# A change to a kernel

A Trainium2 kernel in raw Bass. Each change is traced through the code before it is run; then its result is given, and at the end why.

## The inputs

From the reference program:

~~~python
kernel_name = 'mk_perceiver_d1_seqx_r8_4521a3'
~~~

The reference program's inputs, by name, type and shape:

~~~text
x: float32 [1, 128, 512]
ctx_4096: float32 [1, 2048, 512]
L0_xattn_Wq: float32 [512, 4096]
L0_xattn_Wk: float32 [512, 1024]
L0_xattn_Wv: float32 [512, 1024]
L0_xattn_Wo: float32 [4096, 512]
L0_xattn_q_norm_w: float32 [128]
L0_xattn_k_norm_w: float32 [128]
L0_attn_in_proj_w: float32 [10304, 512]
L0_attn_conv_weight: float32 [6144, 4]
L0_attn_conv_bias: float32 [6144]
L0_attn_dt_bias: float32 [64]
L0_attn_A_log: float32 [64]
L0_attn_D: float32 [64]
L0_attn_norm_weight: float32 [4096]
L0_attn_out_proj_w: float32 [512, 4096]
L0_ffn_weight: float32 [512, 512]
L0_ffn_bias: float32 [512]
L0_ffn_lora_A: float32 [3, 16, 512]
L0_ffn_lora_B: float32 [3, 512, 16]
L0_ffn_lora_start_indices: int32 [4]
~~~

## The kernel

This version passes the check below. Parts that the changes do not touch are left out, as marked.

~~~python
from contextlib import ExitStack
import numpy as np
import concourse.bass as bass
from concourse import mybir
F32 = mybir.dt.float32
F32R = mybir.dt.float32r
I32 = mybir.dt.int32
ALU = mybir.AluOpType
ACT = mybir.ActivationFunctionType
AX = mybir.AxisListType
P = 128
Q = 128
CTX = 2048
KV = CTX + Q
DM = 512
DC = DM // P
HD = 128
HEADS, GROUPS = 32, 8
HPG = HEADS // GROUPS
TILES = KV // P
CHUNK = 512
CHUNKS = CTX // CHUNK
PARTS = CHUNKS + 1
SCORE_BANKS = 5
KT_BATCH = 4
KT_BATCHES = -(-TILES // KT_BATCH)
KN_SLOTS = 2 * KT_BATCH
RMS_EPS = 1e-6
MH, MP, MN, MG = 64, 64, 128, 8
MI = MH * MP
GW = MI // MG
GH = MH // MG
CONV = MI + 2 * MG * MN
TAPS = 4
XBC_TILES = CONV // P
X_TILES = MI // P
BLK = 512
XBC_BLKS, GATE_BLKS = CONV // BLK, MI // BLK
TPB = BLK // P
LN_EPS = 1e-5
ADAPTERS, RANK = 3, 16
AR = ADAPTERS * RANK
def perceiver_program(nc, x, ctx_t, wq, wkv, wo, q_norm, k_norm, w_xbc, w_gate, w_dt, conv_w, conv_b,
                      dt_bias, a_log, d_skip, norm_w, w_out, ffn_w, ffn_b, lora_a, lora_b, starts, picks, out):
    st = ExitStack()
    with st:
        def sem(name):
            return st.enter_context(nc.semaphore(name))
        def sb(name, shape, dt=F32):
            return st.enter_context(nc.sbuf_tensor(name, shape, dt))
        ident = sb("ident", [P, P])
        res = sb("res", [P, DM])
# ... lines 53 to 58 left out
        qkw = sb("qkw", [P, 4])
        bank = [st.enter_context(nc.psum_tensor(f"bank{n}", [P, 512], F32)) for n in range(8)]
        at = ExitStack()
        def asb(name, shape, dt=F32):
            return at.enter_context(nc.sbuf_tensor(name, shape, dt))
        kv_hi = asb("kv_hi", [P, DC, KV], F32R)
        kv_lo = asb("kv_lo", [P, DC, KV], F32R)
        kt_hi = asb("kt_hi", [P, KV], F32R)
        kt_lo = asb("kt_lo", [P, KV], F32R)
        v_hi = asb("v_hi", [P, TILES, HD], F32R)
        v_lo = asb("v_lo", [P, TILES, HD], F32R)
        probs = asb("probs", [P, HPG, KV])
        wkv_raw = asb("wkv_raw", [P, DC, 2 * HD])
        wkv_hi = asb("wkv_hi", [P, DC, 2 * HD], F32R)
        wkv_lo = asb("wkv_lo", [P, DC, 2 * HD], F32R)
        wx_raw = asb("wx_raw", [P, 4, DM])
        wx_hi = asb("wx_hi", [P, 4, DM], F32R)
        wx_lo = asb("wx_lo", [P, 4, DM], F32R)
        qt_hi = asb("qt_hi", [P, HPG * Q], F32R)
        qt_lo = asb("qt_lo", [P, HPG * Q], F32R)
        q_raw = asb("q_raw", [P, HPG, HD])
        q_tmp = asb("q_tmp", [P, HPG, HD])
        pt_hi = [asb(f"pt_hi{n}", [P, HPG * Q], F32R) for n in range(2)]
        pt_lo = [asb(f"pt_lo{n}", [P, HPG * Q], F32R) for n in range(2)]
        o_hi = asb("o_hi", [P, HPG * Q], F32R)
        o_lo = asb("o_lo", [P, HPG * Q], F32R)
        kn = asb("kn", [P, KN_SLOTS, HD])
# ... lines 86 to 92 left out
        part_max = asb("part_max", [P, HPG, PARTS])
        neg_max = asb("neg_max", [P, HPG])
        part_sum = asb("part_sum", [P, HPG, PARTS])
        row_sum = asb("row_sum", [P, HPG])
        inv_sum = asb("inv_sum", [P, HPG])
# ... lines 98 to 110 left out
        after = sb("after", [P, P])
# ... lines 112 to 141 left out
        wkv_in = sem("wkv_in")
# ... lines 143 to 152 left out
        wkv_hi_ok = sem("wkv_hi_ok")
# ... lines 154 to 156 left out
        last_scores = sem("last_scores")
        scores = sem("scores")
        part_max_ok = sem("part_max_ok")
        max_ok = sem("max_ok")
        exp_ok = sem("exp_ok")
# ... lines 162 to 164 left out
        q_raw_ok = sem("q_raw_ok")
# ... lines 166 to 170 left out
        qt_ok = sem("qt_ok")
        qt_hi_ok = sem("qt_hi_ok")
        qt_lo_ok = sem("qt_lo_ok")
        kv_done = sem("kv_done")
        k_ms_ok = sem("k_ms_ok")
        k_rs_ok = sem("k_rs_ok")
        kn_ok = sem("kn_ok")
        v_hi_ok = sem("v_hi_ok")
        v_lo_ok = sem("v_lo_ok")
        k_tp = sem("k_tp")
        kt_hi_ok = sem("kt_hi_ok")
        kt_lo_ok = sem("kt_lo_ok")
        p_tp = sem("p_tp")
        pt_hi_ok = sem("pt_hi_ok")
        pt_lo_ok = sem("pt_lo_ok")
        pv_done = sem("pv_done")
        o_hi_ok = sem("o_hi_ok")
        o_lo_ok = sem("o_lo_ok")
        wo_done = sem("wo_done")
        res_ok = sem("res_ok")
# ... lines 191 to 231 left out
        LOOPED = GROUPS - 1
        SMALL2, FFN_LOADS = 7, 6
        N_BLKS = XBC_BLKS + GATE_BLKS
        W_OUT_AT = N_BLKS % 8
        N_SC = HPG * CHUNKS
        N_EX = HPG * PARTS
        PIECE = 512
        block = st.enter_context(nc.Block())
        def kv_bank(j):
            return bank[2 + j % 3]
        def batch_tiles(b):
            return range(KT_BATCH * b, min(KT_BATCH * b + KT_BATCH, TILES))
        @block.sync
        def _(sp):
            sp.dma_start(res[:, :], x).then_inc(x_in, 16)
            sp.dma_start(qkw[:, 0:1], q_norm).then_inc(small_in, 16)
            sp.dma_start(qkw[:, 1:2], k_norm).then_inc(small_in, 16)
            sp.dma_start(wkv_raw[:, :, :], wkv[0]).then_inc(wkv_in, 16)
            for n in range(CHUNKS):
                sp.dma_start(probs[:, :, n * CHUNK:(n + 1) * CHUNK], ctx_t[:, :, n * CHUNK:(n + 1) * CHUNK])\
# ... lines 252 to 254 left out
            def load_next_projections(i):
                sp.wait_ge(wkv_ok, i + 1)
                sp.dma_start(wkv_raw[:, :, :], wkv[bass.ds(i + 1, 1)].rearrange("g p c n -> p (g c) n")).then_inc(wkv_in, 16)
                sp.wait_ge(wx_ok, i * 2 + 1)
                sp.dma_start(wx_raw[:, :, :], wq[bass.ds(i + 1, 1)].rearrange("g p c n -> p (g c) n")).then_inc(wx_in, 16)
                sp.wait_ge(wx_ok, i * 2 + 2)
                sp.dma_start(wx_raw[:, :, :], wo[bass.ds(i, 1)].rearrange("g p c n -> p (g c) n")).then_inc(wx_in, 16)
# ... lines 262 to 289 left out
        def _(pool):
            steps = [0]
            def link(ins):
                steps[0] += 1
                ins.then_inc(pool_step, 1)
                pool.wait_ge(pool_step, steps[0])
# ... lines 296 to 303 left out
            def layernorm_root(n):
                pool.wait_ge(ln_var, n)
                nc.gpsimd.tensor_tensor(rstd[:, :], mv[:, 1:2], neghalf[:, 0:1], ALU.pow).then_inc(ln_rs, 1)
            def weights_lo(hi_ready, count, raw, hi, lo, done, cols):
                pool.wait_ge(hi_ready, count)
                r, h, l = (t[:, :, :].rearrange("p c n -> p (c n)") for t in (raw, hi, lo))
                for at_ in range(0, cols, PIECE):
                    s = slice(at_, at_ + PIECE)
                    last = nc.gpsimd.tensor_tensor(l[:, s], r[:, s], h[:, s], ALU.subtract)
                last.then_inc(done, 1)
            def key_root(p, j):
                pool.wait_ge(k_ms_ok, p * TILES + (j + 1))
                nc.gpsimd.tensor_tensor(k_rs[:, j:j + 1], k_ms[:, j:j + 1], rms_eps[:, 0:1], ALU.add).then_inc(k_rs_ok, 1)
                pool.wait_ge(k_rs_ok, p * (2 * TILES) + (2 * j + 1))
                nc.gpsimd.tensor_tensor(k_rs[:, j:j + 1], k_rs[:, j:j + 1], neghalf[:, 0:1], ALU.pow).then_inc(k_rs_ok, 1)
            def query_root(p):
                pool.wait_ge(q_ms_ok, p + 1)
                nc.gpsimd.tensor_tensor(q_rs[:, :], q_ms[:, :], inv_hd[:, :], ALU.mult).then_inc(q_rs_ok, 1)
                pool.wait_ge(q_rs_ok, p * 3 + 1)
                nc.gpsimd.tensor_tensor(q_rs[:, :], q_rs[:, :], rms_eps[:, :], ALU.add).then_inc(q_rs_ok, 1)
                pool.wait_ge(q_rs_ok, p * 3 + 2)
                nc.gpsimd.tensor_tensor(q_rs[:, :], q_rs[:, :], neghalf[:, 0:HPG], ALU.pow).then_inc(q_rs_ok, 1)
# ... lines 326 to 332 left out
            def group(i, more):
                if more:
                    weights_lo(wx_hi_ok, i * 2 + 2, wx_raw, wx_hi, wx_lo, wx_ok, 4 * DM)
                    weights_lo(wkv_hi_ok, i + 2, wkv_raw, wkv_hi, wkv_lo, wkv_ok, DC * 2 * HD)
                    for j in range(TILES):
                        key_root(i + 1, j)
                        if j == 3:
                            query_root(i + 1)
                        if j in (7, 9, 11, 13):
                            k = (j - 7) // 2
                            pool.wait_ge(wx_hi_ok, i * 2 + 3)
                            part = nc.gpsimd.tensor_tensor(wx_lo[:, k, :], wx_raw[:, k, :], wx_hi[:, k, :], ALU.subtract)
                            if k == 3:
                                part.then_inc(wx_ok, 1)
                else:
                    weights_lo(wx_hi_ok, i * 2 + 2, wx_raw, wx_hi, wx_lo, wx_ok, 4 * DM)
# ... lines 349 to 383 left out
        def _(act):
            def hi_part(dst, src, done):
                nc.scalar.activation(dst, src, ACT.Copy).then_inc(done, 1)
            def key_squares(p, j):
                act.wait_ge(kv_done, p * TILES + (j + 1))
                if not (isinstance(p, int) and j == 0):
                    act.wait_ge(k_ms_ok, p * TILES + j)
                nc.scalar.activation(junk[:, :], kv_bank(j)[:, 0:HD], ACT.Square, scale=HD ** -0.5,
                                     accum_out=k_ms[:, j:j + 1]).then_inc(k_ms_ok, 1)
            def values_hi(j):
                hi_part(v_hi[:, j, :], kv_bank(j)[:, HD:2 * HD], v_hi_ok)
            def keys_hi(p, b):
                t = batch_tiles(b)
                act.wait_ge(k_tp, p * KT_BATCHES + (b + 1))
                hi_part(kt_hi[:, t.start * P:t.stop * P], bank[5][:, 0:len(t) * P], kt_hi_ok)
            def queries_raw(p):
                act.wait_ge(q_done, p + 1)
                nc.scalar.activation(q_raw[:, :, :].rearrange("p h d -> p (h d)"), bank[6][:, :], ACT.Copy)\
                    .then_inc(q_raw_ok, 1)
            def queries_hi(p):
                act.wait_ge(qt_ok, p + 1)
                hi_part(qt_hi[:, :], q_tmp[:, :, :].rearrange("p h d -> p (h d)"), qt_hi_ok)
            def exps_hi(i, j):
                act.wait_ge(p_tp, i * TILES + (j + 1))
                if j >= 2:
                    act.wait_ge(pv_done, i * TILES + (j - 1))
                hi_part(pt_hi[j % 2][:, :], bank[(j + 1) % 2][:, :], pt_hi_ok)
            act.wait_ge(ctx_in[0], 16)
            hi_part(kv_hi[:, :, 0:CHUNK], probs[:, :, 0:CHUNK], ctx_hi_ok)
            act.wait_ge(ln_tp, 1)
# ... lines 414 to 428 left out
            def group(i, more):
                for h in range(HPG):
                    act.wait_ge(max_ok, i * HPG + (h + 1))
                    for c in range(PARTS):
                        if c < CHUNKS:
                            src, dst = bank[(CHUNKS * h + c) % SCORE_BANKS][:, :], probs[:, h, c * CHUNK:(c + 1) * CHUNK]
                        else:
                            src, dst = bank[5][:, h * P:(h + 1) * P], probs[:, h, CTX:KV]
                        nc.scalar.activation(dst, src, ACT.Exp, bias=neg_max[:, h:h + 1],
                                             accum_out=part_sum[:, h, c:c + 1]).then_inc(exp_ok, 1)
                if more:
                    queries_raw(i + 1)
                exps_hi(i, 0)
                for j in range(TILES):
                    if j + 1 < TILES:
                        exps_hi(i, j + 1)
                    if j + 1 == TILES:
                        act.wait_ge(pv_done, i * TILES + TILES)
                        hi_part(o_hi[:, :], bank[6][:, :], o_hi_ok)
                    if more:
                        key_squares(i + 1, j)
                        act.wait_ge(pv_done, i * TILES + (j + 1))
                        values_hi(j)
                        if j == 8:
                            queries_hi(i + 1)
                        if j >= 6 and (j - 6) % KT_BATCH == 0 and j < 15:
                            keys_hi(i + 1, (j - 6) // KT_BATCH)
                if more:
                    keys_hi(i + 1, 3)
                    keys_hi(i + 1, 4)
# ... lines 459 to 461 left out
            act.wait_ge(ln_tp, 2)
            nc.scalar.activation(xnt[:, :, :].rearrange("p c n -> p (c n)"), bank[0][:, :], ACT.Copy).then_inc(xnt_ok, 1)
            act.wait_ge(small2_in, 16 * SMALL2)
            nc.scalar.activation(neg_a[:, :], alog[:, :], ACT.Exp).then_inc(sp_act, 1)
# ... lines 466 to 469 left out
            def last_tap(n):
                act.wait_ge(blk_done, n + 1)
                if n >= 2:
                    act.wait_ge(conv_ok, n - 1)
                for t in range(TPB):
                    k = TPB * n + t
                    last = nc.scalar.activation(cacc[n % 2][:, t, :], bank[2 + n % 2][:, t * P:(t + 1) * P], ACT.Identity,
                                                scale=cw[:, k, TAPS - 1:TAPS], bias=cb[:, k:k + 1])
                last.then_inc(tap0_ok, 1)
            def conv_silu(n):
                act.wait_ge(taps_ok, n + 1)
                if n < GATE_BLKS:
                    if n >= 2:
                        act.wait_ge(x_tp, n - 1)
                    dst = xc_t[n % 2][:, :, :]
                else:
                    dst = bc_t[:, TPB * (n - GATE_BLKS):TPB * (n - GATE_BLKS + 1), :]
                nc.scalar.activation(dst, cacc[n % 2][:, :, :], ACT.Silu).then_inc(conv_ok, 1)
            def x_back(n):
                act.wait_ge(x_tp, n + 1)
                nc.scalar.activation(xs[:, n * BLK:(n + 1) * BLK], bank[4 + n % 2][:, :], ACT.Copy).then_inc(xs_ok, 1)
# ... lines 491 to 525 left out
        def _(dve):
            steps = [0]
            def link(ins):
                steps[0] += 1
                ins.then_inc(dve_step, 1)
                dve.wait_ge(dve_step, steps[0])
            def lo_part(dst, src, hi, done):
                nc.vector.tensor_tensor(dst, src, hi, ALU.subtract).then_inc(done, 1)
            def layernorm(n):
                link(nc.vector.bn_stats(stats[:, :], res[:, :]))
                link(nc.vector.bn_aggr(mv[:, :], stats[:, :]))
                nc.vector.tensor_scalar(mv[:, 1:2], mv[:, 1:2], LN_EPS, None, ALU.add).then_inc(ln_var, 1)
                dve.wait_ge(ln_rs, n)
                nc.vector.tensor_scalar(xn[:, :], res[:, :], mv[:, 0:1], rstd[:, 0:1], ALU.subtract, ALU.mult)\
                    .then_inc(ln_out, 1)
            def weights_hi(raw, hi, done):
                nc.vector.tensor_copy(hi[:, :, :], raw[:, :, :]).then_inc(done, 1)
            def keys_normed(p, j):
                dve.wait_ge(k_rs_ok, p * (2 * TILES) + (2 * j + 2))
                if j >= KN_SLOTS:
                    dve.wait_ge(k_tp, p * KT_BATCHES + (j // KT_BATCH - 1))
                nc.vector.tensor_scalar(kn[:, j % KN_SLOTS, :], kv_bank(j)[:, 0:HD], k_rs[:, j:j + 1], None, ALU.mult)\
                    .then_inc(kn_ok, 1)
            def values_lo(p, j):
                dve.wait_ge(v_hi_ok, p * TILES + (j + 1))
                lo_part(v_lo[:, j, :], kv_bank(j)[:, HD:2 * HD], v_hi[:, j, :], v_lo_ok)
            def keys_lo(p, b):
                t = batch_tiles(b)
                s = slice(t.start * P, t.stop * P)
                dve.wait_ge(kt_hi_ok, p * KT_BATCHES + (b + 1))
                lo_part(kt_lo[:, s], bank[5][:, 0:len(t) * P], kt_hi[:, s], kt_lo_ok)
            def queries_squares(p):
                dve.wait_ge(q_raw_ok, p + 1)
                nc.vector.tensor_tensor(q_tmp[:, :, :], q_raw[:, :, :], q_raw[:, :, :], ALU.mult).then_inc(q_sq_ok, 1)
                dve.wait_ge(q_sq_ok, p + 1)
                nc.vector.tensor_reduce(q_ms[:, :], q_tmp[:, :, :], AX.X, ALU.add).then_inc(q_ms_ok, 1)
            def queries_normed(p):
                dve.wait_ge(q_rs_ok, p * 3 + 3)
                nc.vector.tensor_tensor(q_tmp[:, :, :], q_raw[:, :, :], q_rs[:, :].unsqueeze(2).broadcast_to([P, HPG, HD]),
                                        ALU.mult).then_inc(qn_ok, 1)
            def queries_weighted(p):
                dve.wait_ge(q_tp, p + 1)
                nc.vector.tensor_scalar(q_tmp[:, :, :].rearrange("p h d -> p (h d)"), bank[7][:, :], qkw[:, 2:3], None,
                                        ALU.mult).then_inc(qt_ok, 1)
            def queries_lo(p):
                dve.wait_ge(qt_hi_ok, p + 1)
                lo_part(qt_lo[:, :], q_tmp[:, :, :].rearrange("p h d -> p (h d)"), qt_hi[:, :], qt_lo_ok)
            def exps_lo(i, j):
                dve.wait_ge(pt_hi_ok, i * TILES + (j + 1))
                lo_part(pt_lo[j % 2][:, :], bank[(j + 1) % 2][:, :], pt_hi[j % 2][:, :], pt_lo_ok)
            dve.sem_inc(res_ok, 1)
            dve.wait_ge(x_in, 16)
            dve.wait_ge(const_ok, 5)
            layernorm(1)
            dve.wait_ge(small_in, 32)
            link(nc.vector.tensor_scalar(qkw[:, 2:3], qkw[:, 0:1], qkw[:, 1:2], float(HD) ** -0.5, ALU.mult, ALU.mult))
            dve.wait_ge(wkv_in, 16)
            weights_hi(wkv_raw, wkv_hi, wkv_hi_ok)
            dve.wait_ge(xt_hi_ok, 1)
# ... lines 585 to 606 left out
            keys_normed(0, TILES - 1)
            keys_lo(0, 3)
            keys_lo(0, 4)
            def group(i, more):
                if more:
                    dve.wait_ge(wx_in, i * 32 + 32)
                    dve.wait_ge(q_done, i + 1)
                    dve.wait_ge(wo_done, i * HPG + 1)
                    weights_hi(wx_raw, wx_hi, wx_hi_ok)
                    dve.wait_ge(wkv_in, i * 16 + 32)
                    dve.wait_ge(kv_done, i * TILES + TILES)
                    weights_hi(wkv_raw, wkv_hi, wkv_hi_ok)
                dve.wait_ge(last_scores, i + 1)
                nc.vector.tensor_reduce(part_max[:, :, CHUNKS], bank[5][:, :].rearrange("p (h n) -> p h n", h=HPG),
                                        AX.X, ALU.max).then_inc(part_max_ok, 1)
                for h in range(HPG):
                    for c in range(CHUNKS):
                        n = CHUNKS * h + c
                        dve.wait_ge(scores, i * N_SC + (n + 1))
                        nc.vector.tensor_reduce(part_max[:, h, c:c + 1], bank[n % SCORE_BANKS][:, :], AX.X, ALU.max)\
                            .then_inc(part_max_ok, 1)
                    dve.wait_ge(part_max_ok, i * (N_SC + 1) + (CHUNKS * (h + 1) + 1))
                    nc.vector.tensor_reduce(neg_max[:, h:h + 1], part_max[:, h, :], AX.X, ALU.max, negate=True)\
                        .then_inc(max_ok, 1)
                exps_lo(i, 0)
                for j in range(TILES):
                    if j + 1 < TILES:
                        exps_lo(i, j + 1)
                    if j == 1:
                        dve.wait_ge(exp_ok, i * N_EX + N_EX)
                        nc.vector.tensor_reduce(row_sum[:, :], part_sum[:, :, :], AX.X, ALU.add).then_inc(sum_ok, 1)
                        dve.wait_ge(sum_ok, i + 1)
                        nc.vector.reciprocal(inv_sum[:, :], row_sum[:, :]).then_inc(inv_ok, 1)
                    if more and j >= 1:
                        keys_normed(i + 1, j - 1)
                    if j + 1 == TILES:
                        dve.wait_ge(o_hi_ok, i + 1)
                        lo_part(o_lo[:, :], bank[6][:, :], o_hi[:, :], o_lo_ok)
                    if more:
                        values_lo(i + 1, j)
                        if j == 2:
                            queries_squares(i + 1)
                        if j == 4:
                            queries_normed(i + 1)
                        if j == 7:
                            queries_weighted(i + 1)
                        if j == 9:
                            queries_lo(i + 1)
                        if j >= 6 and (j - 6) % KT_BATCH == 0 and j < 15:
                            keys_lo(i + 1, (j - 6) // KT_BATCH)
                    if j == 6:
                        if more:
                            dve.wait_ge(q_done, i + 2)
                            dve.wait_ge(wx_in, i * 32 + 48)
                        else:
                            dve.wait_ge(wo_done, i * HPG + 1)
                            dve.wait_ge(wx_in, i * 32 + 32)
                        weights_hi(wx_raw, wx_hi, wx_hi_ok)
                if more:
                    keys_normed(i + 1, TILES - 1)
                    keys_lo(i + 1, 3)
                for h in range(HPG):
                    dve.wait_ge(wo_done, i * HPG + (h + 2))
                    dve.wait_ge(res_ok, i * HPG + (h + 1))
                    if h == 0:
                        dve.wait_ge(inv_ok, i + 1)
                    nc.vector.scalar_tensor_tensor(out=res[:, :], in0=bank[7 - h % 2][:, :], scalar=inv_sum[:, h:h + 1],
                                                   in1=res[:, :], op0=ALU.mult, op1=ALU.add).then_inc(res_ok, 1)
                if more:
                    keys_lo(i + 1, 4)
            with dve.Fori(0, LOOPED) as i:
                group(i, True)
            group(LOOPED, False)
            dve.wait_ge(res_ok, HPG * GROUPS + 1)
            layernorm(2)
            dve.wait_ge(small2_in, 16 * SMALL2)
            dve.wait_ge(dt_done, 1)
            X, NA, E, U, L, T = (sp_t[:, k, :] for k in range(6))
# ... lines 685 to 722 left out
            def segments(g):
                if g >= 2:
                    dve.wait_ge(seg_done, 2 * (g - 1))
                nc.vector.tensor_tensor(seg[g % 2][:, :, :], a_dt[:, g * GH:(g + 1) * GH].unsqueeze(2).broadcast_to([P, GH, P]),
                                        after[:, :].unsqueeze(1).broadcast_to([P, GH, P]), ALU.mult).then_inc(seg_ok, 1)
# ... lines 728 to 766 left out
        def _(pe):
            def split_product(dst, a_hi, a_lo, b_hi, b_lo, start, stop):
                nc.tensor.matmul(dst, a_hi, b_hi, start=start, stop=False)
                nc.tensor.matmul(dst, a_hi, b_lo, start=False, stop=False)
                return nc.tensor.matmul(dst, a_lo, b_hi, start=False, stop=stop)
            def rows_transposed(n):
                pe.wait_ge(ln_out, n)
                for c in range(DC):
                    last = nc.tensor.transpose(bank[0][:, c * P:(c + 1) * P], xn[:, c * P:(c + 1) * P], ident[:, :])
                last.then_inc(ln_tp, 1)
            def queries():
                for c in range(DC):
                    last = split_product(bank[6][:, :], kv_hi[:, c, CTX:KV], kv_lo[:, c, CTX:KV], wx_hi[:, c, :], wx_lo[:, c, :],
                                         c == 0, c == DC - 1)
                last.then_inc(q_done, 1)
            def queries_transposed(p):
                pe.wait_ge(qn_ok, p + 1)
                for h in range(HPG):
                    last = nc.tensor.transpose(bank[7][:, h * P:(h + 1) * P], q_tmp[:, h, :], ident[:, :])
                last.then_inc(q_tp, 1)
            def keys_values(p, j):
                if j >= 3:
                    pe.wait_ge(v_lo_ok, p * TILES + (j - 2))
                    pe.wait_ge(kn_ok, p * TILES + (j - 2))
                t = slice(j * P, (j + 1) * P)
                for c in range(DC):
                    last = split_product(kv_bank(j)[:, 0:2 * HD], kv_hi[:, c, t], kv_lo[:, c, t], wkv_hi[:, c, :], wkv_lo[:, c, :],
                                         c == 0, c == DC - 1)
                last.then_inc(kv_done, 1)
            def keys_transposed(p, b):
                t = batch_tiles(b)
                pe.wait_ge(kn_ok, p * TILES + t.stop)
                if b >= 1:
                    pe.wait_ge(kt_lo_ok, p * KT_BATCHES + b)
                for k, j in enumerate(t):
                    last = nc.tensor.transpose(bank[5][:, k * P:(k + 1) * P], kn[:, j % KN_SLOTS, :], ident[:, :])
                last.then_inc(k_tp, 1)
            pe.sem_inc(wo_done, 1)
            pe.wait_ge(const_ok, 5)
# ... lines 806 to 821 left out
                    keys_transposed(0, (j - 6) // KT_BATCH)
            keys_transposed(0, 3)
            keys_transposed(0, 4)
            def group(i, more):
                def exps_transposed(j):
                    if j == 0:
                        pe.wait_ge(exp_ok, i * N_EX + (3 * PARTS + 1))
                    elif j == 1:
                        pe.wait_ge(exp_ok, i * N_EX + N_EX)
                    if j >= 2:
                        pe.wait_ge(pt_lo_ok, i * TILES + (j - 1))
                    for h in range(HPG):
                        last = nc.tensor.transpose(bank[(j + 1) % 2][:, h * P:(h + 1) * P], probs[:, h, j * P:(j + 1) * P],
                                                   ident[:, :])
                    last.then_inc(p_tp, 1)
                pe.wait_ge(qt_lo_ok, i + 1)
                pe.wait_ge(kt_lo_ok, i * KT_BATCHES + KT_BATCHES)
                for h in range(HPG):
                    s = slice(h * P, (h + 1) * P)
                    last = split_product(bank[5][:, s], qt_hi[:, s], qt_lo[:, s], kt_hi[:, CTX:KV], kt_lo[:, CTX:KV], True, True)
                last.then_inc(last_scores, 1)
                pe.wait_ge(v_lo_ok, i * TILES + TILES)
                for h in range(HPG):
                    s = slice(h * P, (h + 1) * P)
                    for c in range(CHUNKS):
                        n = CHUNKS * h + c
                        if n >= SCORE_BANKS:
                            m = n - SCORE_BANKS
                            pe.wait_ge(exp_ok, i * N_EX + (m // CHUNKS * PARTS + m % CHUNKS + 1))
                        k = slice(c * CHUNK, (c + 1) * CHUNK)
                        split_product(bank[n % SCORE_BANKS][:, :], qt_hi[:, s], qt_lo[:, s], kt_hi[:, k], kt_lo[:, k], True, True)\
                            .then_inc(scores, 1)
                if more:
                    pe.wait_ge(res_ok, i * HPG + 1)
                    pe.wait_ge(wx_ok, i * 2 + 2)
                    queries()
                    pe.wait_ge(wkv_ok, i + 2)
                    pe.wait_ge(exp_ok, i * N_EX + (3 * PARTS + 1))
                    keys_values(i + 1, 0)
                exps_transposed(0)
                exps_transposed(1)
                for j in range(TILES):
                    if 1 <= j < TILES - 1:
                        exps_transposed(j + 1)
                    if more and j in (6, 10, 14):
                        keys_transposed(i + 1, (j - 6) // KT_BATCH)
                    if more and j == 6:
                        queries_transposed(i + 1)
                    pe.wait_ge(pt_lo_ok, i * TILES + (j + 1))
                    if j == 0 and more:
                        pe.wait_ge(q_raw_ok, i + 2)
                    if j == 0 and not more:
                        pe.wait_ge(res_ok, i * HPG + 1)
                    split_product(bank[6][:, :], v_hi[:, j, :], v_lo[:, j, :], pt_hi[j % 2][:, :], pt_lo[j % 2][:, :],
                                  j == 0, j == TILES - 1).then_inc(pv_done, 1)
                    if more and j < TILES - 2:
                        keys_values(i + 1, j + 1)
                if more:
                    keys_values(i + 1, TILES - 1)
                    keys_transposed(i + 1, 3)
                pe.wait_ge(wx_ok, i * 2 + (3 if more else 2))
                pe.wait_ge(o_lo_ok, i + 1)
                if more:
                    pe.wait_ge(qt_ok, i + 2)
                for h in range(HPG):
                    s = slice(h * P, (h + 1) * P)
                    if h >= 2:
                        pe.wait_ge(res_ok, i * HPG + h)
                    split_product(bank[7 - h % 2][:, :], o_hi[:, s], o_lo[:, s], wx_hi[:, h, :], wx_lo[:, h, :], True, True)\
                        .then_inc(wo_done, 1)
                if more:
                    keys_transposed(i + 1, 4)
            with pe.Fori(0, LOOPED) as i:
                group(i, True)
            group(LOOPED, False)
            def product(dst, lhs, rhs):
                for c in range(DC):
                    last = nc.tensor.matmul(dst, lhs(c), rhs(c), start=c == 0, stop=c == DC - 1)
                return last
# ... lines 901 to 904 left out
            def x_transposed(n):
                pe.wait_ge(conv_ok, n + 1)
                if n >= 2:
                    pe.wait_ge(xs_ok, n - 1)
                for t in range(TPB):
                    last = nc.tensor.transpose(bank[4 + n % 2][:, t * P:(t + 1) * P], xc_t[n % 2][:, t, :], ident[:, :])
                last.then_inc(x_tp, 1)
# ... lines 912 to 984 left out
def kernel(**inputs):
    from concourse import bacc
    from concourse.bass_utils import run_bass_kernel_spmd
    def a(name):
        return np.asarray(inputs[name])
    def chunks(m):
        return np.ascontiguousarray(m.reshape(-1, P, m.shape[1]).transpose(1, 0, 2))
    def column_blocks(m, width):
        return np.ascontiguousarray(m.reshape(m.shape[0] // P, P, -1, width).transpose(2, 1, 0, 3))
# ... lines 994 to 1022 left out
    for name, v in arrays.items():
        given[f"in_{name}"] = np.ascontiguousarray(v)
        args.append(nc.dram_tensor(f"in_{name}", v.shape, mybir.dt.from_np(v.dtype), kind="ExternalInput").ap())
    args.append(nc.dram_tensor("layer_out", (Q, DM), F32, kind="ExternalOutput").ap())
# ... lines 1027 to 1030 left out
~~~

## The check

Each version is built for the chip and then run in the instruction-level simulator with its race detector on. The run must end, and the outputs must be finite and agree with the reference within bounds. A version can fail by a data race, a semaphore race, a deadlock, NaN or inf, wrong values, a read of memory that it has not written, or a refusal by the build. The simulator fills memory that was never written with NaN and refuses most reads of bytes that still belong to an earlier tile. The race detector takes semaphore waits and drains, with what follows from them, as order. Queue order serves between TensorE's matmuls and transposes, except in the row-tile case below; on another engine it does not order a compute instruction's write after an earlier compute instruction's read, whatever the distance. It also counts as data races, when nothing orders them, two engines on one PSUM bank and 32-partition quadrant, reads included; two matmuls from different row tiles of one tiling mode into one bank and quadrant; and two Pool instructions in which different Q7 cores both read or both write the same 16 partitions, the cores being counted from each operand's start partition. A wait on an engine's compute instruction covers its earlier compute instructions. Most reads of SBUF or PSUM bytes last written under another tensor's name are refused, padding included.

## Change 1, to the kernel above

~~~diff
--- before.py
+++ after.py
@@ -21,7 +21,7 @@
 CHUNK = 512
 CHUNKS = CTX // CHUNK
 PARTS = CHUNKS + 1
-SCORE_BANKS = 5
+SCORE_BANKS = 7
 KT_BATCH = 4
 KT_BATCHES = -(-TILES // KT_BATCH)
 KN_SLOTS = 2 * KT_BATCH
@@ -237,8 +237,15 @@
         N_EX = HPG * PARTS
         PIECE = 512
         block = st.enter_context(nc.Block())
+        q_bank, out_bank, key_bank = bank[2], bank[6], bank[7]
+        def exp_bank(j):
+            return bank[j % 2]
         def kv_bank(j):
-            return bank[2 + j % 3]
+            return bank[3 + j % 3]
+        def wo_bank(h):
+            return bank[5 + h % 2]
+        def exps_before(n):
+            return n // CHUNKS * PARTS + n % CHUNKS + 1
         def batch_tiles(b):
             return range(KT_BATCH * b, min(KT_BATCH * b + KT_BATCH, TILES))
         @block.sync
@@ -336,7 +343,7 @@
                     weights_lo(wkv_hi_ok, i + 2, wkv_raw, wkv_hi, wkv_lo, wkv_ok, DC * 2 * HD)
                     for j in range(TILES):
                         key_root(i + 1, j)
-                        if j == 3:
+                        if j == 2:
                             query_root(i + 1)
                         if j in (7, 9, 11, 13):
                             k = (j - 7) // 2
@@ -395,10 +402,10 @@
             def keys_hi(p, b):
                 t = batch_tiles(b)
                 act.wait_ge(k_tp, p * KT_BATCHES + (b + 1))
-                hi_part(kt_hi[:, t.start * P:t.stop * P], bank[5][:, 0:len(t) * P], kt_hi_ok)
+                hi_part(kt_hi[:, t.start * P:t.stop * P], key_bank[:, 0:len(t) * P], kt_hi_ok)
             def queries_raw(p):
                 act.wait_ge(q_done, p + 1)
-                nc.scalar.activation(q_raw[:, :, :].rearrange("p h d -> p (h d)"), bank[6][:, :], ACT.Copy)\
+                nc.scalar.activation(q_raw[:, :, :].rearrange("p h d -> p (h d)"), q_bank[:, :], ACT.Copy)\
                     .then_inc(q_raw_ok, 1)
             def queries_hi(p):
                 act.wait_ge(qt_ok, p + 1)
@@ -407,7 +414,7 @@
                 act.wait_ge(p_tp, i * TILES + (j + 1))
                 if j >= 2:
                     act.wait_ge(pv_done, i * TILES + (j - 1))
-                hi_part(pt_hi[j % 2][:, :], bank[(j + 1) % 2][:, :], pt_hi_ok)
+                hi_part(pt_hi[j % 2][:, :], exp_bank(j)[:, :], pt_hi_ok)
             act.wait_ge(ctx_in[0], 16)
             hi_part(kv_hi[:, :, 0:CHUNK], probs[:, :, 0:CHUNK], ctx_hi_ok)
             act.wait_ge(ln_tp, 1)
@@ -433,26 +440,28 @@
                         if c < CHUNKS:
                             src, dst = bank[(CHUNKS * h + c) % SCORE_BANKS][:, :], probs[:, h, c * CHUNK:(c + 1) * CHUNK]
                         else:
-                            src, dst = bank[5][:, h * P:(h + 1) * P], probs[:, h, CTX:KV]
+                            src, dst = key_bank[:, h * P:(h + 1) * P], probs[:, h, CTX:KV]
                         nc.scalar.activation(dst, src, ACT.Exp, bias=neg_max[:, h:h + 1],
                                              accum_out=part_sum[:, h, c:c + 1]).then_inc(exp_ok, 1)
                 if more:
                     queries_raw(i + 1)
                 exps_hi(i, 0)
+                if more:
+                    key_squares(i + 1, 0)
                 for j in range(TILES):
                     if j + 1 < TILES:
                         exps_hi(i, j + 1)
+                        if more:
+                            key_squares(i + 1, j + 1)
+                    act.wait_ge(pv_done, i * TILES + (j + 1))
                     if j + 1 == TILES:
-                        act.wait_ge(pv_done, i * TILES + TILES)
-                        hi_part(o_hi[:, :], bank[6][:, :], o_hi_ok)
+                        hi_part(o_hi[:, :], out_bank[:, :], o_hi_ok)
                     if more:
-                        key_squares(i + 1, j)
-                        act.wait_ge(pv_done, i * TILES + (j + 1))
                         values_hi(j)
-                        if j == 8:
+                        if j == 7:
                             queries_hi(i + 1)
-                        if j >= 6 and (j - 6) % KT_BATCH == 0 and j < 15:
-                            keys_hi(i + 1, (j - 6) // KT_BATCH)
+                        if j in (5, 9, 13):
+                            keys_hi(i + 1, (j - 5) // KT_BATCH)
                 if more:
                     keys_hi(i + 1, 3)
                     keys_hi(i + 1, 4)
@@ -553,7 +562,7 @@
                 t = batch_tiles(b)
                 s = slice(t.start * P, t.stop * P)
                 dve.wait_ge(kt_hi_ok, p * KT_BATCHES + (b + 1))
-                lo_part(kt_lo[:, s], bank[5][:, 0:len(t) * P], kt_hi[:, s], kt_lo_ok)
+                lo_part(kt_lo[:, s], key_bank[:, 0:len(t) * P], kt_hi[:, s], kt_lo_ok)
             def queries_squares(p):
                 dve.wait_ge(q_raw_ok, p + 1)
                 nc.vector.tensor_tensor(q_tmp[:, :, :], q_raw[:, :, :], q_raw[:, :, :], ALU.mult).then_inc(q_sq_ok, 1)
@@ -565,14 +574,14 @@
                                         ALU.mult).then_inc(qn_ok, 1)
             def queries_weighted(p):
                 dve.wait_ge(q_tp, p + 1)
-                nc.vector.tensor_scalar(q_tmp[:, :, :].rearrange("p h d -> p (h d)"), bank[7][:, :], qkw[:, 2:3], None,
+                nc.vector.tensor_scalar(q_tmp[:, :, :].rearrange("p h d -> p (h d)"), q_bank[:, :], qkw[:, 2:3], None,
                                         ALU.mult).then_inc(qt_ok, 1)
             def queries_lo(p):
                 dve.wait_ge(qt_hi_ok, p + 1)
                 lo_part(qt_lo[:, :], q_tmp[:, :, :].rearrange("p h d -> p (h d)"), qt_hi[:, :], qt_lo_ok)
             def exps_lo(i, j):
                 dve.wait_ge(pt_hi_ok, i * TILES + (j + 1))
-                lo_part(pt_lo[j % 2][:, :], bank[(j + 1) % 2][:, :], pt_hi[j % 2][:, :], pt_lo_ok)
+                lo_part(pt_lo[j % 2][:, :], exp_bank(j)[:, :], pt_hi[j % 2][:, :], pt_lo_ok)
             dve.sem_inc(res_ok, 1)
             dve.wait_ge(x_in, 16)
             dve.wait_ge(const_ok, 5)
@@ -607,54 +616,63 @@
             keys_normed(0, TILES - 1)
             keys_lo(0, 3)
             keys_lo(0, 4)
+            def chunk_maximum(i, n):
+                dve.wait_ge(scores, i * N_SC + (n + 1))
+                nc.vector.tensor_reduce(part_max[:, n // CHUNKS, n % CHUNKS:n % CHUNKS + 1], bank[n % SCORE_BANKS][:, :],
+                                        AX.X, ALU.max).then_inc(part_max_ok, 1)
+            def latents_maxima(i):
+                dve.wait_ge(last_scores, i + 1)
+                nc.vector.tensor_reduce(part_max[:, :, CHUNKS], key_bank[:, :].rearrange("p (h n) -> p h n", h=HPG),
+                                        AX.X, ALU.max).then_inc(part_max_ok, 1)
+            def head_maximum(i, h):
+                dve.wait_ge(part_max_ok, i * (N_SC + 1) + (CHUNKS * (h + 1) + 1))
+                nc.vector.tensor_reduce(neg_max[:, h:h + 1], part_max[:, h, :], AX.X, ALU.max, negate=True)\
+                    .then_inc(max_ok, 1)
+            for c in range(CHUNKS):
+                chunk_maximum(0, c)
+            latents_maxima(0)
+            head_maximum(0, 0)
             def group(i, more):
                 if more:
                     dve.wait_ge(wx_in, i * 32 + 32)
                     dve.wait_ge(q_done, i + 1)
                     dve.wait_ge(wo_done, i * HPG + 1)
                     weights_hi(wx_raw, wx_hi, wx_hi_ok)
-                    dve.wait_ge(wkv_in, i * 16 + 32)
-                    dve.wait_ge(kv_done, i * TILES + TILES)
-                    weights_hi(wkv_raw, wkv_hi, wkv_hi_ok)
-                dve.wait_ge(last_scores, i + 1)
-                nc.vector.tensor_reduce(part_max[:, :, CHUNKS], bank[5][:, :].rearrange("p (h n) -> p h n", h=HPG),
-                                        AX.X, ALU.max).then_inc(part_max_ok, 1)
-                for h in range(HPG):
+                for h in range(1, HPG):
                     for c in range(CHUNKS):
-                        n = CHUNKS * h + c
-                        dve.wait_ge(scores, i * N_SC + (n + 1))
-                        nc.vector.tensor_reduce(part_max[:, h, c:c + 1], bank[n % SCORE_BANKS][:, :], AX.X, ALU.max)\
-                            .then_inc(part_max_ok, 1)
-                    dve.wait_ge(part_max_ok, i * (N_SC + 1) + (CHUNKS * (h + 1) + 1))
-                    nc.vector.tensor_reduce(neg_max[:, h:h + 1], part_max[:, h, :], AX.X, ALU.max, negate=True)\
-                        .then_inc(max_ok, 1)
+                        chunk_maximum(i, CHUNKS * h + c)
+                    head_maximum(i, h)
+                    if h == 1 and more:
+                        dve.wait_ge(wkv_in, i * 16 + 32)
+                        dve.wait_ge(kv_done, i * TILES + TILES)
+                        weights_hi(wkv_raw, wkv_hi, wkv_hi_ok)
                 exps_lo(i, 0)
                 for j in range(TILES):
                     if j + 1 < TILES:
                         exps_lo(i, j + 1)
-                    if j == 1:
+                    if j == 2:
                         dve.wait_ge(exp_ok, i * N_EX + N_EX)
                         nc.vector.tensor_reduce(row_sum[:, :], part_sum[:, :, :], AX.X, ALU.add).then_inc(sum_ok, 1)
                         dve.wait_ge(sum_ok, i + 1)
                         nc.vector.reciprocal(inv_sum[:, :], row_sum[:, :]).then_inc(inv_ok, 1)
-                    if more and j >= 1:
-                        keys_normed(i + 1, j - 1)
+                    if more:
+                        keys_normed(i + 1, j)
                     if j + 1 == TILES:
                         dve.wait_ge(o_hi_ok, i + 1)
-                        lo_part(o_lo[:, :], bank[6][:, :], o_hi[:, :], o_lo_ok)
+                        lo_part(o_lo[:, :], out_bank[:, :], o_hi[:, :], o_lo_ok)
                     if more:
                         values_lo(i + 1, j)
-                        if j == 2:
+                        if j == 1:
                             queries_squares(i + 1)
-                        if j == 4:
+                        if j == 3:
                             queries_normed(i + 1)
-                        if j == 7:
+                        if j == 6:
                             queries_weighted(i + 1)
-                        if j == 9:
+                        if j == 8:
                             queries_lo(i + 1)
-                        if j >= 6 and (j - 6) % KT_BATCH == 0 and j < 15:
-                            keys_lo(i + 1, (j - 6) // KT_BATCH)
-                    if j == 6:
+                        if j in (5, 9, 13):
+                            keys_lo(i + 1, (j - 5) // KT_BATCH)
+                    if j == 7:
                         if more:
                             dve.wait_ge(q_done, i + 2)
                             dve.wait_ge(wx_in, i * 32 + 48)
@@ -663,17 +681,20 @@
                             dve.wait_ge(wx_in, i * 32 + 32)
                         weights_hi(wx_raw, wx_hi, wx_hi_ok)
                 if more:
-                    keys_normed(i + 1, TILES - 1)
                     keys_lo(i + 1, 3)
+                    for c in range(CHUNKS - 1):
+                        chunk_maximum(i + 1, c)
+                    keys_lo(i + 1, 4)
+                    chunk_maximum(i + 1, CHUNKS - 1)
+                    latents_maxima(i + 1)
+                    head_maximum(i + 1, 0)
                 for h in range(HPG):
                     dve.wait_ge(wo_done, i * HPG + (h + 2))
                     dve.wait_ge(res_ok, i * HPG + (h + 1))
                     if h == 0:
                         dve.wait_ge(inv_ok, i + 1)
-                    nc.vector.scalar_tensor_tensor(out=res[:, :], in0=bank[7 - h % 2][:, :], scalar=inv_sum[:, h:h + 1],
+                    nc.vector.scalar_tensor_tensor(out=res[:, :], in0=wo_bank(h)[:, :], scalar=inv_sum[:, h:h + 1],
                                                    in1=res[:, :], op0=ALU.mult, op1=ALU.add).then_inc(res_ok, 1)
-                if more:
-                    keys_lo(i + 1, 4)
             with dve.Fori(0, LOOPED) as i:
                 group(i, True)
             group(LOOPED, False)
@@ -776,13 +797,13 @@
                 last.then_inc(ln_tp, 1)
             def queries():
                 for c in range(DC):
-                    last = split_product(bank[6][:, :], kv_hi[:, c, CTX:KV], kv_lo[:, c, CTX:KV], wx_hi[:, c, :], wx_lo[:, c, :],
+                    last = split_product(q_bank[:, :], kv_hi[:, c, CTX:KV], kv_lo[:, c, CTX:KV], wx_hi[:, c, :], wx_lo[:, c, :],
                                          c == 0, c == DC - 1)
                 last.then_inc(q_done, 1)
             def queries_transposed(p):
                 pe.wait_ge(qn_ok, p + 1)
                 for h in range(HPG):
-                    last = nc.tensor.transpose(bank[7][:, h * P:(h + 1) * P], q_tmp[:, h, :], ident[:, :])
+                    last = nc.tensor.transpose(q_bank[:, h * P:(h + 1) * P], q_tmp[:, h, :], ident[:, :])
                 last.then_inc(q_tp, 1)
             def keys_values(p, j):
                 if j >= 3:
@@ -799,7 +820,7 @@
                 if b >= 1:
                     pe.wait_ge(kt_lo_ok, p * KT_BATCHES + b)
                 for k, j in enumerate(t):
-                    last = nc.tensor.transpose(bank[5][:, k * P:(k + 1) * P], kn[:, j % KN_SLOTS, :], ident[:, :])
+                    last = nc.tensor.transpose(key_bank[:, k * P:(k + 1) * P], kn[:, j % KN_SLOTS, :], ident[:, :])
                 last.then_inc(k_tp, 1)
             pe.sem_inc(wo_done, 1)
             pe.wait_ge(const_ok, 5)
@@ -822,75 +843,87 @@
                     keys_transposed(0, (j - 6) // KT_BATCH)
             keys_transposed(0, 3)
             keys_transposed(0, 4)
+            def chunk_scores(i, n):
+                h, c = n // CHUNKS, n % CHUNKS
+                s, k = slice(h * P, (h + 1) * P), slice(c * CHUNK, (c + 1) * CHUNK)
+                split_product(bank[n % SCORE_BANKS][:, :], qt_hi[:, s], qt_lo[:, s], kt_hi[:, k], kt_lo[:, k], True, True)\
+                    .then_inc(scores, 1)
+            def latents_scores(p):
+                pe.wait_ge(kt_lo_ok, p * KT_BATCHES + KT_BATCHES)
+                for h in range(HPG):
+                    s = slice(h * P, (h + 1) * P)
+                    last = split_product(key_bank[:, s], qt_hi[:, s], qt_lo[:, s], kt_hi[:, CTX:KV], kt_lo[:, CTX:KV], True, True)
+                last.then_inc(last_scores, 1)
+            pe.wait_ge(qt_lo_ok, 1)
+            pe.wait_ge(kt_lo_ok, CHUNKS)
+            pe.wait_ge(v_lo_ok, TILES - 1)
+            for c in range(CHUNKS):
+                chunk_scores(0, c)
+            latents_scores(0)
             def group(i, more):
                 def exps_transposed(j):
                     if j == 0:
-                        pe.wait_ge(exp_ok, i * N_EX + (3 * PARTS + 1))
+                        pe.wait_ge(exp_ok, i * N_EX + exps_before(14))
                     elif j == 1:
+                        pe.wait_ge(exp_ok, i * N_EX + exps_before(15))
+                    elif j == 2:
                         pe.wait_ge(exp_ok, i * N_EX + N_EX)
                     if j >= 2:
                         pe.wait_ge(pt_lo_ok, i * TILES + (j - 1))
                     for h in range(HPG):
-                        last = nc.tensor.transpose(bank[(j + 1) % 2][:, h * P:(h + 1) * P], probs[:, h, j * P:(j + 1) * P],
+                        last = nc.tensor.transpose(exp_bank(j)[:, h * P:(h + 1) * P], probs[:, h, j * P:(j + 1) * P],
                                                    ident[:, :])
                     last.then_inc(p_tp, 1)
-                pe.wait_ge(qt_lo_ok, i + 1)
-                pe.wait_ge(kt_lo_ok, i * KT_BATCHES + KT_BATCHES)
-                for h in range(HPG):
-                    s = slice(h * P, (h + 1) * P)
-                    last = split_product(bank[5][:, s], qt_hi[:, s], qt_lo[:, s], kt_hi[:, CTX:KV], kt_lo[:, CTX:KV], True, True)
-                last.then_inc(last_scores, 1)
-                pe.wait_ge(v_lo_ok, i * TILES + TILES)
-                for h in range(HPG):
-                    s = slice(h * P, (h + 1) * P)
-                    for c in range(CHUNKS):
-                        n = CHUNKS * h + c
-                        if n >= SCORE_BANKS:
-                            m = n - SCORE_BANKS
-                            pe.wait_ge(exp_ok, i * N_EX + (m // CHUNKS * PARTS + m % CHUNKS + 1))
-                        k = slice(c * CHUNK, (c + 1) * CHUNK)
-                        split_product(bank[n % SCORE_BANKS][:, :], qt_hi[:, s], qt_lo[:, s], kt_hi[:, k], kt_lo[:, k], True, True)\
-                            .then_inc(scores, 1)
+                for n in range(CHUNKS, N_SC):
+                    if n == 4:
+                        pe.wait_ge(v_lo_ok, i * TILES + TILES)
+                        pe.wait_ge(kn_ok, i * TILES + TILES)
+                    elif n == 5:
+                        pe.wait_ge(res_ok, i * HPG + 1)
+                    elif n >= SCORE_BANKS:
+                        pe.wait_ge(exp_ok, i * N_EX + exps_before(n - SCORE_BANKS))
+                    chunk_scores(i, n)
                 if more:
-                    pe.wait_ge(res_ok, i * HPG + 1)
                     pe.wait_ge(wx_ok, i * 2 + 2)
+                    pe.wait_ge(exp_ok, i * N_EX + exps_before(9))
                     queries()
                     pe.wait_ge(wkv_ok, i + 2)
-                    pe.wait_ge(exp_ok, i * N_EX + (3 * PARTS + 1))
+                    pe.wait_ge(exp_ok, i * N_EX + exps_before(10))
                     keys_values(i + 1, 0)
+                    pe.wait_ge(exp_ok, i * N_EX + exps_before(11))
+                    keys_values(i + 1, 1)
                 exps_transposed(0)
                 exps_transposed(1)
                 for j in range(TILES):
                     if 1 <= j < TILES - 1:
                         exps_transposed(j + 1)
-                    if more and j in (6, 10, 14):
-                        keys_transposed(i + 1, (j - 6) // KT_BATCH)
-                    if more and j == 6:
+                    if more and j in (5, 9, 13):
+                        keys_transposed(i + 1, (j - 5) // KT_BATCH)
+                    if more and j == 5:
                         queries_transposed(i + 1)
                     pe.wait_ge(pt_lo_ok, i * TILES + (j + 1))
-                    if j == 0 and more:
-                        pe.wait_ge(q_raw_ok, i + 2)
-                    if j == 0 and not more:
-                        pe.wait_ge(res_ok, i * HPG + 1)
-                    split_product(bank[6][:, :], v_hi[:, j, :], v_lo[:, j, :], pt_hi[j % 2][:, :], pt_lo[j % 2][:, :],
+                    split_product(out_bank[:, :], v_hi[:, j, :], v_lo[:, j, :], pt_hi[j % 2][:, :], pt_lo[j % 2][:, :],
                                   j == 0, j == TILES - 1).then_inc(pv_done, 1)
-                    if more and j < TILES - 2:
-                        keys_values(i + 1, j + 1)
+                    if more and j + 2 < TILES:
+                        keys_values(i + 1, j + 2)
                 if more:
-                    keys_values(i + 1, TILES - 1)
                     keys_transposed(i + 1, 3)
+                    pe.wait_ge(qt_lo_ok, i + 2)
+                    for c in range(CHUNKS):
+                        if c == 3:
+                            keys_transposed(i + 1, 4)
+                            pe.wait_ge(v_lo_ok, i * TILES + (2 * TILES - 1))
+                            pe.wait_ge(kn_ok, i * TILES + (2 * TILES - 1))
+                        chunk_scores(i + 1, c)
+                    latents_scores(i + 1)
                 pe.wait_ge(wx_ok, i * 2 + (3 if more else 2))
                 pe.wait_ge(o_lo_ok, i + 1)
-                if more:
-                    pe.wait_ge(qt_ok, i + 2)
                 for h in range(HPG):
                     s = slice(h * P, (h + 1) * P)
                     if h >= 2:
                         pe.wait_ge(res_ok, i * HPG + h)
-                    split_product(bank[7 - h % 2][:, :], o_hi[:, s], o_lo[:, s], wx_hi[:, h, :], wx_lo[:, h, :], True, True)\
+                    split_product(wo_bank(h)[:, :], o_hi[:, s], o_lo[:, s], wx_hi[:, h, :], wx_lo[:, h, :], True, True)\
                         .then_inc(wo_done, 1)
-                if more:
-                    keys_transposed(i + 1, 4)
             with pe.Fori(0, LOOPED) as i:
                 group(i, True)
             group(LOOPED, False)
~~~

### Trace

1. Hunks, in order.
 - `SCORE_BANKS` 5→7: chunk n of the scores uses bank n % 7, so banks 0–6.
 - New names: `q_bank` = bank 2, `out_bank` = 6, `key_bank` = 7, `exp_bank(j)` = 0/1, `wo_bank(h)` = 5/6, and `exps_before`; `kv_bank(j)` moves to 3/4/5.
 - Pool: `query_root` moves to j == 2.
 - ACT: renamed banks; `key_squares` runs one tile earlier; the `pv_done` wait now covers `more` and not; `queries_hi` at 7, `keys_hi` at 5, 9, 13.
 - DVE: renamed banks; head 0's maxima move into the prologue and the previous group's tail; `wkv` split moves after h == 1; row sums at j == 2; `keys_normed(i + 1, j)` replaces `keys_normed(i + 1, j - 1)`; query and key steps come one earlier.
 - PE: renamed banks; head 0's scores move to the tail; new waits per chunk; `keys_values` runs two tiles ahead.

2. Score banks. Chunks 7–13 use banks 0–6, chunks 14 and 15 use banks 0 and 1. Chunk 7 waits for `exps_before(0)` = 1, chunk 15 for `exps_before(8)` = 11, which is the first exp of head 2 (heads 0 and 1 give 10). That matches chunk 8 on bank 1. Each exp follows `max_ok`, so the DVE maximum of the same bank also precedes the overwrite.

3. Do the reused banks free in time? `queries()` writes bank 2, last held by chunk 9, after `exps_before(9)`. `keys_values(i+1, 0)` takes bank 3 after chunk 10, and tile 1 takes bank 4 after chunk 11. Tile 2 (bank 5, chunk 12) and `out_bank` (bank 6, chunk 13) follow `exps_transposed(1)`, which waits for chunk 15. Transposes 0 and 1 use banks 0 and 1 after chunks 14 and 15. Transposing tiles 0 and 1 reads only chunk 0 of each head, so head 3's chunk 12 is enough; tile 2 on waits for all `N_EX` = 20. These close.

4. Next group's early scores. Chunks 0 and 1 hit banks 0 and 1 after PE has waited for `pt_lo_ok` of tile 16, covering both exp banks. Chunk 2 hits `q_bank`, whose DVE read precedes `qt_lo_ok`. Chunk 3 hits bank 3, last held by key tile 15; the wait of `2 * TILES - 1` = 33 relative counts gives 16 tiles, through tile 15. Chunk 4 waits for tile 16 on bank 4. Chunks 5 and 6 wait for `res_ok` at `i*HPG + 1`; with the initial increment this covers every earlier group's output-bank read. These are ordered.

5. Maxima counts. The first head needs `4*1 + 1` = 5 increments: four chunks plus `latents_maxima`, which are all issued before `head_maximum(0, 0)`. Head 3 needs 17, which is `N_SC + 1`. The tail repeats this for i + 1. No count is short.

6. Could the earlier steps cycle? DVE trip 1 makes squares, and Pool's `query_root` comes after `key_root(2)`, whose square ACT issues at trip 1. DVE trip 3 then has `q_rs_ok`. PE's `queries_transposed` at j == 5 needs trip 3's `qn_ok`, and DVE's trip 6 takes `q_tp`. `keys_transposed` batch 0 at PE trip 5 needs four normed keys, which DVE gives by trip 3. Pool's j == 7 wait needs DVE trip 7's `weights_hi`, and `key_root(7)` is issued before that wait. No cycle appears.

7. The key/value bank has two readers on different engines. ACT's `values_hi(j)` reads `kv_bank(j)[:, HD:2 * HD]`; DVE's `keys_normed(i + 1, j)` reads `kv_bank(j)[:, 0:HD]`. The Trainium skill's PSUM page makes a ScalarE read beside a VectorE read of one bank and quadrant a collision, even at disjoint columns. What orders them? Before the change, DVE ran `values_lo(i+1, j)` in trip j and `keys_normed(i+1, j)` only in trip j + 1, so `v_hi_ok` ordered the ACT read first. Now trip j runs `exps_lo(j+1)`, `keys_normed(j)`, then `values_lo(j)`, and the `v_hi_ok` wait comes after the normed read.

8. Does `keys_normed(j)` still follow `values_hi(j)` another way? Its `k_rs_ok` comes from Pool after `key_squares(j)`. ACT issues that square in trip j - 1, ahead of `values_hi(j-1)` (before the loop for j = 0). `exps_lo(j+1)` waits for `exps_hi(j+1)`, which ACT issues in trip j before `values_hi(j)`. Earlier DVE `values_lo(j-1)` covers only `values_hi(j-1)`. So no edge in this direction.

9. Does `values_hi(j)` follow `keys_normed(j)`? Its closest wait is `pv_done` for tile j. PE's product j waits for `pt_lo_ok` count j + 1, meaning `exps_lo(j)`, which DVE issues in trip j - 1, ahead of `keys_normed(j)`. ACT's other path is `key_squares(j+1)`, through `kv_done`: PE's tile j + 1 waits for `kn_ok` count j - 1, meaning tiles through j - 2. Try j = 0: ACT waits for product 0, tile 1's `kv_done` and transpose 1; none requires `keys_normed(0)`. Middle j = 8: PE has waited for `kn_ok` count 7 by tile 9 and batch 0 for 4, which still leaves tile 8 open. Last j = 16: batch 2 covers 12 tiles and tile 16's own product covers 14, so tile 16 is open. The two reads on banks 3, 4 and 5 are unordered in every trip.

10. Remaining places: `wo_bank(0)` = 5 follows the wait through key tile 15, covering tile 14 on that bank; `wo_bank(1)` = 6 follows `o_lo_ok`. `key_bank` rewrites follow `kt_lo_ok` or the exp waits. The prologue is partly left out, but step 9 lies wholly in printed lines.

11. The forecast rests on the moved `keys_normed`: it left the cover of `values_lo`'s `v_hi_ok` wait, and ACT gained no `kn_ok` wait. The missing order is in the wait graph on every schedule, starting with tile 0 of the first looped group. The expected report is a PSUM bank conflict between ACT and DVE; no deadlock or count fault was found ahead of it.

Verdict before the run: it fails with a data race (chance of passing: 6 in 100).

### Result

The version failed with a data race.

~~~text
PsumBankConflict: PSUM bank conflict (core 0): Activation READ(bank3) and the earlier DVE READ(bank3) both use PSUM bank 3, partitions 0-31, and nothing orders them: the earlier instruction is DVE instruction #82 and engine Activation is only synchronized with DVE instructions through #80.
Prior Instruction I-1455 : DVE TensorScalarPtr wait:S[k_rs_ok]>=R[DVE_tmp_1452] out=[dt.float32@kn_set:[[1024, 128], [1, 128]]] in=[dt.float32@bank3_set:[[512, 128], [1, 128]], dt.float32@k_rs_set:[[17, 128], [1, 1]]] op0=AluOpType.mult reverse0=False op1=AluOpType.bypass reverse1=False apply_transpose=False is_tensor_scalar_addr=False is_scalar_tensor_tensor=False is_tensor_tensor_scan=False negate_second_output=False  update:S[kn_ok]++1
Current Instruction I-691 : ACT Activation wait:S[pv_done]>=R[Activation_tmp_668] out=[dt.float32r@v_hi_set:[[2176, 128], [1, 128]]] in=[dt.float32@bank3_set+128:[[512, 128], [1, 128]], 0, 1, 0] func=ActivationFunctionType.Copy  update:S[v_hi_ok]++1
~~~

## Trying a fix

Step 9 found it: the message's DVE `TensorScalarPtr`, #82, is `keys_normed`, the Activation `Copy` is `values_hi`, both on bank3, and `pv_done` reaches only #80. A repair can order the pair. A `kn_ok` wait on ACT keeps the moved `keys_normed` where the change put it.

~~~diff
--- before.py
+++ after.py
@@ -458,4 +458,5 @@
                         hi_part(o_hi[:, :], out_bank[:, :], o_hi_ok)
                     if more:
+                        act.wait_ge(kn_ok, (i + 1) * TILES + (j + 1))
                         values_hi(j)
                         if j == 7:
~~~

The count includes tile j of group i + 1, so `values_hi(j)` follows its normed read; `values_lo(j)` still follows `v_hi_ok`. DVE reaches that read needing only `exps_hi(j + 1)` and square j, both issued earlier on ACT, Pool's root j, and for j >= 8 key transposes of PE trips 5, 9 or 13. No cycle appears. Remaining risk is a hidden second fault in the other moved steps or a left-out line. Chance of passing: 86 in 100.

The patched version passed the check.

The run confirms, for the simulator, that the `kn_ok` wait closes the race and makes no deadlock; the patched version was not run on a chip. It cures the fault and keeps the earlier `keys_normed`, giving up a `values_hi(j)` that could start before it. The forecast's "needing only" is too narrow: DVE also waits for `exp_ok` in trip 2 and for `v_hi_ok` of tile j - 1 before, and trip 16 has no `exps_hi(j + 1)`.

## Why change 1 failed

The rule that decides the case is in the message, and the PSUM page agrees: two engines in one bank and quadrant collide, reads at disjoint columns included. The passing kernel normed key j after `values_lo(i + 1, j)`, so its `v_hi_ok` wait came first.

A chip can be harmed: the page measured ScalarE reads against VectorE reads raising the error and returning wrong data when they overlap. This kernel on a chip was not run.

The trace in hindsight. Step 9, with steps 7 and 8, decided it. A few small index slips do not touch the finding. Step 7: "`keys_normed(i+1, j)` only in trip j + 1" is false for j = 16; the passing kernel issued `keys_normed(i + 1, TILES - 1)` after the loop. Step 9: "`exps_lo(j)`, which DVE issues in trip j - 1" is false for j = 0, where `exps_lo(i, 0)` stands before the loop. Steps 7 and 8 give every trip j an `exps_lo(j+1)`, and step 9 gives it a `key_squares(j+1)`; trip 16 has neither. Step 9's `kn_ok` wait for tile j + 1 exists only from j = 2 on, since `keys_values` waits only from tile 3.

The doubts on banks, counts and cycles in steps 2 to 6 and 10 are settled for the simulator by the patched version's pass. The left-out prologue did not carry the verdict. The trace named no second fault, and the run showed none.

To carry over. When an instruction that reads or writes a PSUM bank moves ahead of a sibling that waits on another engine, check whether that wait was also the moved instruction's only order against the other engine's accesses to the same bank and quadrant, reads and disjoint columns included.
